# A change to a kernel

A Trainium2 kernel in raw Bass for eight cores. Each change is traced through the code before it is run; then its result is given, and at the end why.

## The inputs

From the reference program:

~~~python
kernel_name = 'mk_decoder_preln_d1_seqx_r4_b8f7da'
~~~

The reference program's inputs, by name, type and shape, before any split over the cores:

~~~text
x: float32 [8, 256, 256]
itok_S_0_31: int32 [256]
ctx_1024: float32 [8, 256, 256]
L0_attn_WQ: float32 [16, 256, 64]
L0_attn_WK: float32 [16, 256, 64]
L0_attn_WV_down: float32 [16, 256, 64]
L0_attn_WV_up: float32 [16, 64, 256]
L0_ffn_gate_w: float32 [1024, 256]
L0_ffn_up_w: float32 [1024, 256]
L0_ffn_down_w: float32 [256, 1024]
L0_ffn_s_in: float32 [1]
L0_ffn_s_in_down: float32 [1]
~~~

## The kernel

This version passes the check below. Parts that the changes do not touch are left out, as marked.

~~~python
from contextlib import ExitStack
import concourse.bass as bass
from concourse import mybir
ALU = mybir.AluOpType
ACT = mybir.ActivationFunctionType
AX = mybir.AxisListType
F32 = mybir.dt.float32
BF16 = mybir.dt.bfloat16
I32 = mybir.dt.int32
P = 128
CORES = 8
FP4_MAX = 6.0
# ... lines 13 to 19 left out
MAGIC, FLOOR = 15 / 16 * 2.0 ** 22, 1.125
ROOT, BASE = 0.43 * 2.0 ** 11, 70 * 2.0 ** 16
# ... lines 22 to 25 left out
def decoder_layer(nc, x, ctx_t, wkq, wv_down, wv_up, gate_w, up_w, down_w, out):
    S, E = out.shape
# ... lines 28 to 30 left out
    I = IC * P
# ... lines 32 to 34 left out
    HALVES = S // P
    NB_X, NB_H, NB_W = E // BLOCK, I // BLOCK, I * E // P // BLOCK
    GCOLS = HD // GROUPS
    HALF_I = I // 2
    CHUNK = I * E // P // 2
    assert (S, E, H, HALVES, EC, IC, PAIRS) == (256, 256, 16, 2, 2, 8, 8)
    with ExitStack() as stack:
        def sb(name, shape, dt=F32):
            return stack.enter_context(nc.sbuf_tensor(name, shape, dt))
        def sem(name):
            return stack.enter_context(nc.semaphore(name))
        wkq_raw = sb("wkq_raw", [P, GROUPS, 2, EC, GCOLS])
        wv_raw = sb("wv_raw", [P, EC, HD])
        wo_sb = sb("wo_sb", [P, PAIRS, E])
        ctx_sb = sb("ctx_sb", [P, L, EC, E])
# ... lines 50 to 56 stand in the diff
        minus_half = sb("minus_half", [P, HALVES])
        layer_sel = sb("layer_sel", [P, HALVES, L])
        sc = sb("sc", [P, 24])
# ... lines 60 to 64 left out
        xnT = sb("xnT", [P, EC, S])
        xs = sb("xs", [P, HALVES, E])
        res = sb("res", [P, HALVES, E])
        ln_stats = sb("ln_stats", [P, 3, HALVES, 6])
# ... lines 69 to 74 stand in the diff
        kq_prod = sb("kq_prod", [P, PAIRS, S])
        row_min = sb("row_min", [P, HALVES, H])
        row_bias = sb("row_bias", [P, HALVES, H])
# ... lines 78 to 82 left out
        xn2 = sb("xn2", [P, HALVES, E])
        xn2T = sb("xn2T", [P, HALVES, EC, P])
        xn3 = xn2
        xqT = sb("xqT", [P, HALVES, EC, P], BF16)
        hid = T0[:].rearrange("p k j s -> p (k j s)").rearrange("p (h i) -> p h i", h=HALVES)
        h_y = wv_raw
        silu_g = T1[:].rearrange("p f j s -> p (f j s)").rearrange("p (h j i) -> p h j i", h=HALVES, j=2)
        vT = sb("vT", [P, PAIRS, S])
        gateT = sb("gateT", [P, EC, I], BF16)
        upT = sb("upT", [P, EC, I], BF16)
        kq_later = kq[:].rearrange("p k n s -> p (k n s)").bitcast(BF16).rearrange("p (u f) -> p u f", u=4)
        h_m, h_q = (kq_later[:, i].rearrange("p (h i) -> p h i", h=HALVES) for i in range(2))
        hqT = kq_later[:, 2].rearrange("p (h c t) -> p h c t", h=HALVES, c=IC)
        downT = kq_later[:, 3].rearrange("p (c o) -> p c o", c=IC)
        SMALL, S8, INV = 5, 4, 3
        w_y = sb("w_y", [P, 2, CHUNK])
        w_m = sb("w_m", [P, 2, CHUNK], BF16)
        w_s = sb("w_s", [P, 3, SMALL, NB_W])
# ... lines 101 to 103 left out
        x_s = sb("x_s", [P, HALVES, SMALL, NB_X])
        h_s = sb("h_s", [P, SMALL, HALVES, NB_H])
        idx_f = sb("idx_f", [P, 3, HALVES])
        bank = [stack.enter_context(nc.psum_tensor(f"bank{i}", [P, 512], F32)) for i in range(8)]
        xnT_ps = bank[6][:].rearrange("p (c s) -> p c s", c=EC)
        qk_ps = [bank[i][:].rearrange("p (n s) -> p n s", n=2) for i in (0, 1)]
        sc_ps = [bank[i] for i in (2, 3, 4, 5)]
# ... lines 111 to 126 left out
        w_in = [sem(f"{n}_in") for n in ("gate", "up", "down")]
        wv_in, wo_in = sem("wv_in"), sem("wo_in")
        ctx_in = [sem(f"ctx_in{i}") for i in range(2)]
        stored = [sem(f"stored{h}") for h in range(HALVES)]
        rows_ready, attn_zero = sem("rows_ready"), sem("attn_zero")
        const_step, ident_done, const_done, rows_step = sem("const_step"), sem("ident_done"), sem("const_done"), sem("rows_step")
# ... lines 133 to 138 stand in the diff
        xnT_full, xnT_ready = sem("xnT_full"), sem("xnT_ready")
        layer_step = sem("layer_step")
        masks_ready = sem("masks_ready")
        qk_full, kq_ready, prod_ready, diag_full = sem("qk_full"), sem("kq_ready"), sem("prod_ready"), sem("diag_full")
# ... lines 143 to 146 left out
        bias_ready = [sem(f"bias{h}_ready") for h in range(HALVES)]
        exp_done = [sem(f"exp{h}_done") for h in range(HALVES)]
        dg_ready = sem("dg_ready")
        dg_shifted = [sem(f"dg{h}_shifted") for h in range(HALVES)]
# ... lines 151 to 153 left out
        attnT_ready = [sem(f"attnT{h}_ready") for h in range(HALVES)]
        v_full, v_copied = sem("v_full"), sem("v_copied")
        spread_full = [sem(f"spread{h}_full") for h in range(HALVES)]
# ... lines 157 to 162 left out
        amax_done, wmax_all = sem("amax_done"), sem("wmax_all")
# ... lines 164 to 169 left out
        h_m_full = [sem(f"h{h}_m_full") for h in range(HALVES)]
        w_m_ready, w_sum, w_rounded, w_clipped, w_done = sem("w_m_ready"), sem("w_sum"), sem("w_rounded"), sem("w_clipped"), sem("w_done")
        wt_full, wt_copied = sem("wt_full"), sem("wt_copied")
        xq_done = [sem(f"xq{h}_done") for h in range(HALVES)]
        xqT_full = [sem(f"xqT{h}_full") for h in range(HALVES)]
        xqT_ready = [sem(f"xqT{h}_ready") for h in range(HALVES)]
        gate_full = [sem(f"gate{h}_full") for h in range(HALVES)]
# ... lines 177 to 185 stand in the diff
        down_full = [sem(f"down{h}_full") for h in range(HALVES)]
        out_ready = [sem(f"out{h}_ready") for h in range(HALVES)]
        (GS_G, GS_U, GS_D, C_G, C_U, C_D, SC_X, R_X, SC_H, R_H,
# ... lines 189 to 191 left out
        def half_blocks(j):
            return slice(j * NB_H // 2, (j + 1) * NB_H // 2)
        def col(c):
            return sc[:, c:c + 1]
        def blocks_of(ap):
            return ap.rearrange("p (n k) -> p n k", k=BLOCK)
        def spread(ap):
            return ap.unsqueeze(2).to_broadcast([P, ap.shape[1], BLOCK])
        def flat(ap):
            return ap.rearrange("p a b -> p (a b)")
        def chunk(n, f):
            return slice(f * CHUNK, (f + 1) * CHUNK)
        def wq4(n, f):
            return ffn_raw[:, n, chunk(n, f)].bitcast(BF16)[:, 0:CHUNK]
        def heads0(u):
            m, j = divmod(u, 2)
            return slice(4 * m + j, 4 * m + 4, 2)
        def heads1(u):
            m, j = divmod(u, 2)
            return slice(8 * m + j, 8 * m + 8, 2)
        def half_rows(h):
            return slice(h * P, (h + 1) * P)
        block = stack.enter_context(nc.Block())
        @block.sync
        def _(sp):
# ... lines 217 to 226 left out
            for h in range(HALVES):
                sp.wait_ge(out_ready[h], 1)
                sp.dma_start(out[half_rows(h)], res[:, h]).then_inc(stored[h], 16)
# ... lines 230 to 232 left out
        def _(pool):
            nc.gpsimd.memset(ident[:], 0.0).then_inc(const_step, 1)
            nc.gpsimd.memset(tri_neg[:], 0.0).then_inc(const_step, 1)
# ... lines 236 to 238 left out
            nc.gpsimd.affine_select(out=ident[:], in_=ident[:], compare_op=ALU.not_equal, fill=1.0, base=0,
                                    pattern=[[-1, P]], channel_multiplier=1).then_inc(ident_done, 1)
            def rstd(i, h):
                pool.wait_ge(ln_vared[i][h], 1)
                nc.gpsimd.tensor_tensor(ln_rstd[:, i, h:h + 1], ln_var[:, i, h:h + 1], minus_half[:, 0:1], ALU.pow).then_inc(ln_ready[i][h], 1)
# ... lines 244 to 248 left out
            def find_layers():
                pool.wait_ge(x_in_done, 16)
                pool_step(nc.gpsimd.tensor_copy(idx_f[:, 0], idx_i))
                pool_step(nc.gpsimd.tensor_scalar(idx_f[:, 1], idx_f[:, 0], 0.0, float(L), ALU.is_lt, ALU.mult))
                pool_step(nc.gpsimd.tensor_tensor(idx_f[:, 2], idx_f[:, 0], idx_f[:, 1], ALU.add))
# ... lines 254 to 257 left out
            def attention_residual():
                pool.wait_ge(xn_ready[0][1], 1)
                nc.gpsimd.tensor_tensor(flat(xs[:]), flat(x_in[:]), flat(xn[:]), ALU.add).then_inc(xs_ready, 1)
            def product(k):
                pool.wait_ge(kq_ready, k + 1)
                nc.gpsimd.tensor_tensor(kq_prod[:, k], kq[:, k, 0], kq[:, k, 1], ALU.mult).then_inc(prod_ready, 1)
            def weight_quotients(w):
                pool.wait_ge(down_inv_ready, 1)
                pool.wait_ge(w_rounded, w - 1)
                n, f = CHUNKS[w]
                nb = slice(f * NB_W // 2, (f + 1) * NB_W // 2)
                nc.gpsimd.tensor_tensor(blocks_of(w_y[:, w % 2]), blocks_of(ffn_raw[:, n, chunk(n, f)]), spread(w_s[:, n, INV, nb]), ALU.mult).then_inc(w_y_ready, 1)
            def weight_round(w):
                pool.wait_ge(w_m_ready, w + 1)
                nc.gpsimd.tensor_tensor(w_y[:, w % 2], w_y[:, w % 2], w_m[:, w % 2], ALU.add).then_inc(w_sum, 1)
                pool.wait_ge(w_sum, w + 1)
                n, f = CHUNKS[w]
                nc.gpsimd.tensor_tensor(wq4(n, f), w_y[:, w % 2], w_m[:, w % 2], ALU.subtract).then_inc(w_rounded, 1)
            def weight_scale(w):
                pool.wait_ge(w_clipped, w + 1)
                n, f = CHUNKS[w]
# ... lines 279 to 302 stand in the diff
            nc.gpsimd.affine_select(out=pair_sel[:, 1:2], in_=pair_sel[:, 1:2], compare_op=ALU.is_ge, fill=1.0, base=D - 1,
                                    pattern=[[0, 1]], channel_multiplier=-1).then_inc(const_done, 1)
            pool.wait_ge(ident_done, 1)
            nc.gpsimd.tensor_copy(ident_b[:], ident[:]).then_inc(const_done, 1)
            rstd(0, 0)
            rstd(0, 1)
            find_layers()
# ... lines 310 to 346 stand in the diff
            def copy_head_rows():
                act.wait_ge(rows_step, PARTS + 1)
                nc.scalar.copy(head_rows[:], rows_f[:].unsqueeze(2).to_broadcast([PARTS * PART_ROWS, H, D])).then_inc(rows_ready, 1)
            def copy_scores0(u):
# ... lines 351 to 353 left out
                nc.scalar.copy(flat(T0[:, u % 4]), sc_ps[u % 4][:]).then_inc(sc_copied[0], 1)
            def exp0(u):
                act.wait_ge(bias_ready[0], u // 2 + 1)
                for i, h in enumerate(range(H)[heads0(u)]):
                    e = nc.scalar.activation(T0[:, u % 4, i], T0[:, u % 4, i], ACT.Exp, bias=row_bias[:, 0, h:h + 1], scale=-EXP_SCALE,
                                             accum_out=row_sum[:, 0, h:h + 1])
                e.then_inc(exp_done[0], 1)
            def copy_scores1(u):
                act.wait_ge(sc_full[1], u + 1)
                nc.scalar.copy(flat(T1[:, u]), sc_ps[u][:]).then_inc(sc_copied[1], 1)
            def exp1(u):
                act.wait_ge(bias_ready[1], u // 2 + 1)
                for i, h in enumerate(range(H)[heads1(u)]):
                    e = nc.scalar.activation(T1[:, u, i], T1[:, u, i], ACT.Exp, bias=row_bias[:, 1, h:h + 1], scale=-EXP_SCALE,
# ... lines 368 to 372 left out
            def diagonal_exp(h):
                act.wait_ge(dg_shifted[h], 1)
                nc.scalar.activation(dg_t[:, h, 2], dg_t[:, h, 1], ACT.Exp, scale=-EXP_SCALE).then_inc(dg_exp[h], 1)
            def copy_attnT(h):
                act.wait_ge(attnT_full[h], 1)
                nc.scalar.copy(attnT[:, h], attnT_ps[0:PARTS * PART_ROWS, 0:P]).then_inc(attnT_ready[h], 1)
            def copy_weights(w):
                act.wait_ge(wt_full, w + 1)
                n, f = CHUNKS[w]
                if n < 2:
                    m = nc.scalar.copy((gateT, upT)[n][:, :, f * HALF_I:(f + 1) * HALF_I], wt_ps.rearrange("p (c o) -> p c o", c=EC))
                else:
                    m = nc.scalar.copy(downT[:, :, f * P:(f + 1) * P], wt_ps.rearrange("p (i o) -> p i o", o=P))
                m.then_inc(wt_copied, 1)
            def weight_magic(w):
                act.wait_ge(w_y_ready, w + 1)
                nc.scalar.activation(w_m[:, w % 2], w_y[:, w % 2], ACT.Abs, scale=MAGIC).then_inc(w_m_full, 1)
            def x_magic(h):
                act.wait_ge(x_y_ready[h], 1)
                nc.scalar.activation(x_m[:, h], x_y[:, h], ACT.Square, scale=ROOT).then_inc(x_m_full[h], 1)
# ... lines 393 to 400 stand in the diff
            def copy_xqT(h):
                act.wait_ge(xqT_full[h], 1)
                nc.scalar.copy(flat(xqT[:, h]), xqT_ps[:, 0:E]).then_inc(xqT_ready[h], 1)
            def silu(h, j):
                act.wait_ge(gate_full[h], j + 1)
                nc.scalar.activation(silu_g[:, h, j], gate_ps[h][j][:], ACT.Silu, scale=col(C_G)).then_inc(silu_ready[h], 1)
            def copy_hqT(h, j):
                act.wait_ge(hqT_full[h], j + 1)
                half = slice(j * IC // 2, (j + 1) * IC // 2)
                nc.scalar.copy(flat(hqT[:, h, half]), hqT_ps[h][j][:, 0:HALF_I]).then_inc(hqT_ready[h], 1)
            def project(k):
                act.wait_ge(qk_full, k + 1)
                nc.scalar.mul(kq[:, k], qk_ps[k % 2], QK_SCALE).then_inc(kq_ready, 1)
            copy_tokens()
            project(0)
            copy_head_rows()
            project(1)
            copy_scores0(0)
            copy_scores0(1)
            project(2)
            project(3)
# ... lines 422 to 488 stand in the diff
                for c in range(EC):
                    m = nc.tensor.matmul(dst, w[:, c], xnT[:, c], start=(c == 0), stop=(c == EC - 1))
                return m
            def project(k):
                g, at = divmod(k * P, GCOLS)
                pe.wait_ge(wkq_in[g], 16)
                if k >= 2:
                    pe.wait_ge(kq_ready, k - 1)
                for n in range(2):
# ... lines 498 to 526 stand in the diff
                pe.wait_ge(prod_ready, k + 1)
                for h in range(HALVES):
                    m = nc.tensor.matmul(diag_ps[:, h, 2 * k:2 * k + 2], kq_prod[:, k, half_rows(h)], pair_sel[:], start=True, stop=True)
                m.then_inc(diag_full, 1)
            def value(f):
                pe.wait_ge(wv_in, 16)
                if f < 2:
                    pe.wait_ge(kq_ready, PAIRS - 1 + f)
                else:
                    pe.wait_ge(v_copied, f - 1)
                for j in range(2):
                    cols = slice((2 * f + j) * P, (2 * f + j + 1) * P)
                    m = weigh(v_ps[f % 2][:, j], wv_raw[:, :, cols])
                m.then_inc(v_full, 1)
            def spread_maxima(n):
                pe.wait_ge(amax_done, n + 1)
                nc.tensor.matmul(wmax_ps[:, n], wmax[:, 0, n:n + 1].to_broadcast([P, P]), ident[:], start=True, stop=True).then_inc(wmax_full, 1)
            def transpose_attention(h, bank7_free=None):
                pe.wait_ge(attn_ready[h], 1)
                if h == 0:
                    pe.wait_ge(wmax_all, 2)
                if bank7_free:
                    pe.wait_ge(*bank7_free)
                nc.tensor.transpose(attnT_ps[0:PARTS * PART_ROWS, 0:P], attn[:, h], ident_b[:]).then_inc(attnT_full[h], 1)
            def spread_attention(h):
                pe.wait_ge(attnT_ready[h], 1)
# ... lines 553 to 572 left out
            def transpose_xn2(h):
                pe.wait_ge(xn_ready[1][h], 1)
# ... lines 575 to 603 left out
            def transpose_x(h, bank7_free):
                pe.wait_ge(xq_done[h], 1)
                pe.wait_ge(*bank7_free)
                for c in range(EC):
                    m = nc.tensor.transpose(xqT_ps[:, c * P:(c + 1) * P], x_q[:, h, c * P:(c + 1) * P], ident_b[:])
                m.then_inc(xqT_full[h], 1)
            def gate_up(h, j):
                pe.wait_ge(xqT_ready[h], 1)
                pe.wait_ge(wt_copied, 3 + j)
                if h == 0:
                    pe.wait_ge(xn_ready[1][1], 1)
# ... lines 615 to 619 left out
                for ps, w, full in ((gate_ps, gateT, gate_full), (up_ps, upT, up_full)):
                    for c in range(EC):
                        m = nc.tensor.matmul(ps[h][j][:], xqT[:, h, c], w[:, c, j * HALF_I:(j + 1) * HALF_I], start=(c == 0), stop=(c == EC - 1))
                    m.then_inc(full[h], 1)
            def transpose_hidden(h, j, bank7_free=None):
                pe.wait_ge(hq_done[h][j], 1)
                if bank7_free:
                    pe.wait_ge(*bank7_free)
                elif h == 1:
                    pe.wait_ge(silu_ready[j], 2 - j)
                else:
                    pe.wait_ge(hid_ready[1], 2)
                for c in range(IC // 2):
                    at = (j * IC // 2 + c) * P
                    m = nc.tensor.transpose(hqT_ps[h][j][:, c * P:(c + 1) * P], h_q[:, h, at:at + P], ident_b[:])
                m.then_inc(hqT_full[h], 1)
            def down(h, j):
                pe.wait_ge(hqT_ready[h], j + 1)
                if j == 0:
                    pe.wait_ge(hid_ready[0], 2)
                    pe.wait_ge(wt_copied, len(CHUNKS))
                for c in range(j * IC // 2, (j + 1) * IC // 2):
                    m = nc.tensor.matmul(down_ps[h], hqT[:, h, c], downT[:, c], start=(c == 0), stop=(c == IC - 1))
                if j == 1:
                    m.then_inc(down_full[h], 1)
# ... lines 645 to 647 left out
            for h in range(HALVES):
                pe.wait_ge(xn_ready[0][h], 1)
# ... lines 650 to 653 left out
            pe.wait_ge(const_done, 4)
            project(0)
# ... lines 656 to 665 stand in the diff
            diagonal(2)
            diagonal(3)
            project(5)
            diagonal(4)
            project(6)
            diagonal(5)
            project(7)
# ... lines 673 to 677 left out
            scores1(0)
            spread_maxima(2)
# ... lines 680 to 693 stand in the diff
            cross(0, 1)
# ... lines 695 to 722 stand in the diff
            def step(ins):
                steps[0] += 1
                ins.then_inc(dve_step, 1)
                dve.wait_ge(dve_step, steps[0])
            def first_moments():
                for h in range(HALVES):
                    nc.vector.bn_stats(ln_stats[:, 0, h], x_in[:, h]).then_inc(ln_stat, 1)
                for h in range(HALVES):
                    dve.wait_ge(ln_stat, h + 1)
                    nc.vector.bn_aggr(ln_mv[:, 0, h], ln_stats[:, 0, h]).then_inc(ln_aggr, 1)
                for h in range(HALVES):
                    dve.wait_ge(ln_aggr, h + 1)
                    nc.vector.tensor_scalar(ln_var[:, 0, h:h + 1], ln_mv[:, 0, h, 1:2], LN_EPS, None, ALU.add).then_inc(ln_vared[0][h], 1)
            def moments(i, h, src):
                step(nc.vector.bn_stats(ln_stats[:, i, h], src))
                step(nc.vector.bn_aggr(ln_mv[:, i, h], ln_stats[:, i, h]))
                nc.vector.tensor_scalar(ln_var[:, i, h:h + 1], ln_mv[:, i, h, 1:2], LN_EPS, None, ALU.add).then_inc(ln_vared[i][h], 1)
# ... lines 740 to 745 stand in the diff
                    dve.wait_ge(sc_copied[half], u + 1)
                    nc.vector.scalar_tensor_tensor(flat(t), flat(t), 0.0, ps[:], ALU.is_equal, ALU.subtract).then_inc(t_ready[half], 1)
# ... lines 748 to 752 left out
                nc.vector.tensor_scalar(row_bias[:, half, n * m:n * m + n], row_min[:, half, n * m:n * m + n], EXP_SCALE, None, ALU.mult).then_inc(bias_ready[half], 1)
            def softmax0(m):
                at = 2 * m % 4
                softmax(0, m, [T0[:, at], T0[:, at + 1]], heads0, sc_ps[at:at + 2])
            def softmax1(m):
                softmax(1, m, [T1[:, 2 * m], T1[:, 2 * m + 1]], heads1, sc_ps[2 * m:2 * m + 2])
            def weight_amax(n):
                dve.wait_ge(w_in[n], 16)
                step(nc.vector.tensor_reduce(w_s[:, n, 0], blocks_of(ffn_raw[:, n]), AX.X, ALU.max, apply_absolute_value=True))
                nc.vector.tensor_reduce(wmax[:, 0, n:n + 1], w_s[:, n, 0], AX.X, ALU.max).then_inc(amax_done, 1)
            def weight_max(n, count):
                dve.wait_ge(wmax_full, n + count)
                nc.vector.tensor_reduce(wmax[:, 1, n:n + count], wmax_ps[:, n:n + count], AX.X, ALU.max).then_inc(wmax_all, 1)
            def weight_scales(n, count):
                dve.wait_ge(wmax_all, (n + count) // 2 + (n + count) % 2)
                cols = lambda c: sc[:, c:c + count]
                step(nc.vector.reciprocal(cols(TMP), wmax[:, 1, n:n + count]))
                step(nc.vector.tensor_scalar(cols(GS_G + n), cols(TMP), FP8_MAX * FP4_MAX, None, ALU.mult))
                nc.vector.tensor_scalar(cols(R_G + n), cols(GS_G + n), NUDGE, None, ALU.mult)
                step(nc.vector.tensor_scalar(cols(SC_G + n), cols(GS_G + n), 1.0 / FP4_MAX, None, ALU.mult))
                block_scales([w_s[:, n:n + count, i] for i in range(SMALL)], range(SC_G + n, SC_G + n + count))
            def scale_down_reciprocals():
                inv = w_s[:, 2, INV]
                nc.vector.tensor_scalar(inv, inv, col(R_D), None, ALU.mult).then_inc(down_inv_ready, 1)
            def input_scales():
                nc.vector.tensor_scalar(col(SC_X), s_in, 1.0 / FP4_MAX, None, ALU.mult)
                nc.vector.tensor_scalar(col(R_X), s_in, NUDGE, None, ALU.mult)
            def output_scales():
                rng = sc[:, C_G:C_D + 1]
                nc.vector.tensor_scalar(sc[:, C_G:C_U + 1], sc[:, GS_G:GS_U + 1], s_in, None, ALU.mult)
                step(nc.vector.tensor_scalar(col(C_D), col(GS_D), s_in_down, None, ALU.mult))
                step(nc.vector.reciprocal(rng, rng))
                step(nc.vector.tensor_scalar(col(TMP), col(C_U), s_in_down, None, ALU.mult))
                nc.vector.tensor_scalar(col(SC_H), col(TMP), 1.0 / FP4_MAX, None, ALU.mult)
                step(nc.vector.tensor_scalar(col(R_H), col(TMP), NUDGE, None, ALU.mult))
            def block_scales(small, scales):
                amax, s, t, inv, s8 = small
                safe, m = s, inv.bitcast(BF16)[:, :, 0:inv.shape[2]]
                for i, scale in enumerate(scales):
                    last = nc.vector.tensor_scalar(s[:, i], amax[:, i], col(scale), FP8_MAX, ALU.mult, ALU.min)
                step(last)
                step(nc.vector.tensor_scalar(m, s, 2.0 ** -6, 2.0 ** 20, ALU.max, ALU.mult))
                step(nc.vector.tensor_tensor(t, s, m, ALU.add))
                nc.vector.scalar_tensor_tensor(safe, t, 2.0 ** 14 + 2.0 ** -9, m, ALU.max, ALU.subtract)
                step(nc.vector.tensor_tensor(s8, t, m, ALU.subtract))
                step(nc.vector.reciprocal(inv, safe))
# ... lines 799 to 802 left out
            def floor(m):
                return nc.vector.tensor_scalar(m, m, FLOOR * MAGIC, None, ALU.max)
            def clip(q):
                return nc.vector.tensor_scalar(q, q, FP4_MAX, -FP4_MAX, ALU.min, ALU.max)
            def weight_quotients(w):
                n, f = CHUNKS[w]
                if w >= 2:
                    dve.wait_ge(w_rounded, w - 1)
                nb = slice(f * NB_W // 2, (f + 1) * NB_W // 2)
                quotients(w_y[:, w % 2], ffn_raw[:, n, chunk(n, f)], R_G + n, w_s[:, n, INV, nb]).then_inc(w_y_ready, 1)
            def weight_floor(w):
                dve.wait_ge(w_m_full, w + 1)
                floor(w_m[:, w % 2]).then_inc(w_m_ready, 1)
            def round_square(q, m, y):
                step(nc.vector.scalar_tensor_tensor(y, m, BASE, y, ALU.add, ALU.subtract))
                return nc.vector.scalar_tensor_tensor(q, m, BASE, y, ALU.add, ALU.subtract)
            def weight_clip(w):
                n, f = CHUNKS[w]
                dve.wait_ge(w_rounded, w + 1)
                clip(wq4(n, f)).then_inc(w_clipped, 1)
# ... lines 823 to 825 left out
            def shift_diagonal(h):
# ... lines 827 to 829 left out
                nc.vector.tensor_tensor(t[:, 1], t[:, 0], row_min[:, h], ALU.subtract).then_inc(dg_shifted[h], 1)
            def attention_weights(h):
# ... lines 832 to 843 left out
                step(nc.vector.tensor_copy(parts[1], t[:, 3]))
                nc.vector.tensor_tensor(parts[2], t[:, 3], parts[1], ALU.subtract).then_inc(attn_ready[h], 1)
            def scale_values(h, q):
                dve.wait_ge(spread_full[h], q + 1)
                v = vT[:, 4 * q:4 * q + 4, half_rows(h)]
                nc.vector.tensor_tensor(v, v, spread_ps[q], ALU.mult).then_inc(v_scaled[h], 1)
            def add_attention(h):
                dve.wait_ge(delta_full[h], 1)
                dve.wait_ge(xs_ready, 1)
                step(nc.vector.scalar_tensor_tensor(res[:, h], delta_ps[h], 1.0 / H, xs[:, h], ALU.mult, ALU.add))
                moments(1, h, res[:, h])
            def select_layers(h, q):
                dve.wait_ge(masks_ready, 1)
                dve.wait_ge(y_full[h], q + 1)
                for i in range(2):
                    l = 2 * q + i
                    add = nc.vector.scalar_tensor_tensor(res[:, h], y_ps[q][:, i], layer_sel[:, h, l:l + 1], res[:, h], ALU.mult, ALU.add)
                    if i == 0:
                        step(add)
                    else:
                        add.then_inc(y_taken[h], 1)
                        dve.wait_ge(y_taken[h], q + 1)
                if q == 3:
                    moments(2, h, res[:, h])
            def x_scales(h):
                dve.wait_ge(xn_ready[2][h], 1)
                small = small_of(x_s[:, h])
                step(nc.vector.tensor_reduce(small[0], blocks_of(xn3[:, h]), AX.X, ALU.max, apply_absolute_value=True))
                block_scales([t.unsqueeze(1) for t in small], [SC_X])
                quotients(x_y[:, h], xn3[:, h], R_X, small[INV]).then_inc(x_y_ready[h], 1)
            def quantise_x(h):
                dve.wait_ge(x_m_full[h], 1)
                q = x_q[:, h]
                step(round_square(q, x_m[:, h], x_y[:, h]))
                step(clip(q))
                nc.vector.tensor_tensor(blocks_of(q), blocks_of(q), spread(x_s[:, h, S8]), ALU.mult).then_inc(xq_done[h], 1)
            def hidden_product(h, j):
                dve.wait_ge(silu_ready[h], j + 1)
                dve.wait_ge(up_full[h], j + 1)
                nc.vector.tensor_tensor(hid[:, h, j * HALF_I:(j + 1) * HALF_I], silu_g[:, h, j], up_ps[h][j][:], ALU.mult).then_inc(hid_ready[h], 1)
# ... lines 884 to 907 stand in the diff
                nc.vector.scalar_tensor_tensor(res[:, h], down_ps[h], col(C_D), res[:, h], ALU.mult, ALU.add).then_inc(out_ready[h], 1)
            dve.wait_ge(x_in_done, 16)
            first_moments()
            for h in range(HALVES):
                normalise(0, h, x_in[:, h], xn[:, h])
# ... lines 913 to 916 left out
            weight_max(0, 2)
            weight_scales(0, 2)
# ... lines 919 to 996 stand in the diff
    import concourse.bacc as bacc
    from concourse.bass_utils import run_bass_kernel_spmd
    x = np.asarray(x)
    B, S, E = x.shape
# ... lines 1001 to 1020 left out
    layers = np.asarray(itok_S_0_31).astype(np.int32).reshape(S // P, P).transpose(1, 0).copy().view(np.float32)
    def by_partition(xb):
        return np.ascontiguousarray(np.concatenate([xb.reshape(S // P, P, E).transpose(1, 0, 2).reshape(P, S // P * E), scales, layers], axis=1))
# ... lines 1024 to 1027 left out
    args.append(nc.dram_tensor("out", (S, E), F32, kind="ExternalOutput").ap())
# ... lines 1029 to 1032 left out
~~~

## The check

Each version is built for the chip and then run in the instruction-level simulator with its race detector on. The run must end, and the outputs must be finite and agree with the reference within bounds. A version can fail by a data race, a semaphore race, a deadlock, NaN or inf, wrong values, a read of memory that it has not written, or a refusal by the build. The simulator fills memory that was never written with NaN and refuses most reads of bytes that still belong to an earlier tile. The race detector takes semaphore waits and drains, with what follows from them, as order. Queue order serves between TensorE's matmuls and transposes, except in the row-tile case below; on another engine it does not order a compute instruction's write after an earlier compute instruction's read, whatever the distance. It also counts as data races, when nothing orders them, two engines on one PSUM bank and 32-partition quadrant, reads included; two matmuls from different row tiles of one tiling mode into one bank and quadrant; and two Pool instructions in which different Q7 cores both read or both write the same 16 partitions, the cores being counted from each operand's start partition. A wait on an engine's compute instruction covers its earlier compute instructions. Most reads of SBUF or PSUM bytes last written under another tensor's name are refused, padding included.

## Change 1, to the kernel above

~~~diff
--- before.py
+++ after.py
@@ -50,7 +50,7 @@
         ffn_raw = sb("ffn_raw", [P, 3, I * E // P])
         ident = sb("ident", [P, P])
         ident_b = sb("ident_b", [P, P], BF16)
-        tri_neg = sb("tri_neg", [P, P], BF16)
+        tri_neg = sb("tri_neg", [P, 2 * P], BF16)
         pair_sel = sb("pair_sel", [P, 2])
         head_rows = sb("head_rows", [PARTS * PART_ROWS, H, D], BF16)
         rows_f = sb("rows_f", [PARTS * PART_ROWS, H])
@@ -69,6 +69,7 @@
         ln_mv = sb("ln_mv", [P, 3, HALVES, 2])
         ln_var = sb("ln_var", [P, 3, HALVES])
         ln_rstd = sb("ln_rstd", [P, 3, HALVES])
+        ln_shift = sb("ln_shift", [P, 3, HALVES])
         kq = sb("kq", [P, PAIRS, 2, S])
         T0 = sb("T0", [P, 4, 2, S])
         T1 = sb("T1", [P, 4, 4, P])
@@ -133,6 +134,7 @@
         ln_stat, ln_aggr = sem("ln_stat"), sem("ln_aggr")
         ln_vared = [[sem(f"ln{i}_vared{h}") for h in range(HALVES)] for i in range(3)]
         ln_ready = [[sem(f"ln{i}_ready{h}") for h in range(HALVES)] for i in range(3)]
+        ln_shifted = [[sem(f"ln{i}_shifted{h}") for h in range(HALVES)] for i in range(3)]
         xn_ready = [[sem(f"xn{i}_ready{h}") for h in range(HALVES)] for i in range(3)]
         dve_step = sem("dve_step")
         xs_ready = sem("xs_ready")
@@ -177,9 +179,6 @@
         up_full = [sem(f"up{h}_full") for h in range(HALVES)]
         silu_ready = [sem(f"silu{h}_ready") for h in range(HALVES)]
         hid_ready = [sem(f"hid{h}_ready") for h in range(HALVES)]
-        h_clipped = [sem(f"h{h}_clipped") for h in range(HALVES)]
-        h_m_ready, h_sum = sem("h_m_ready"), sem("h_sum")
-        h_rounded = [sem(f"h{h}_rounded") for h in range(HALVES)]
         hq_done = [[sem(f"hq{h}_done{j}") for j in range(2)] for h in range(HALVES)]
         hqT_full = [sem(f"hqT{h}_full") for h in range(HALVES)]
         hqT_ready = [sem(f"hqT{h}_ready") for h in range(HALVES)]
@@ -279,24 +278,13 @@
                 q = wq4(n, f)
                 nb = slice(f * NB_W // 2, (f + 1) * NB_W // 2)
                 nc.gpsimd.tensor_tensor(blocks_of(q), blocks_of(q), spread(w_s[:, n, S8, nb]), ALU.mult).then_inc(w_done, 1)
-            def hidden_round(j):
-                cols = slice(j * HALF_I, (j + 1) * HALF_I)
-                y, m = h_y[:, 0, cols], h_m[:, 0, cols]
-                pool.wait_ge(h_m_ready, j + 1)
-                nc.gpsimd.tensor_tensor(y, y, m, ALU.add).then_inc(h_sum, 1)
-                pool.wait_ge(h_sum, j + 1)
-                nc.gpsimd.tensor_tensor(h_q[:, 0, cols], y, m, ALU.subtract).then_inc(h_rounded[0], 1)
-            def hidden_scale(h, j):
-                pool.wait_ge(h_clipped[h], j + 1)
-                q = h_q[:, h, j * HALF_I:(j + 1) * HALF_I]
-                nc.gpsimd.tensor_tensor(blocks_of(q), blocks_of(q), spread(h_s[:, S8, h, half_blocks(j)]), ALU.mult).then_inc(hq_done[h][j], 1)
             nc.gpsimd.memset(rows_f[:], 0.0).then_inc(rows_step, 1)
             for i in range(PARTS):
                 pool.wait_ge(rows_step, i + 1)
                 nc.gpsimd.affine_select(out=rows_f[:], in_=rows_f[:], compare_op=ALU.not_equal, fill=1.0, base=-PART_ROWS * i,
                                         pattern=[[-1, H]], channel_multiplier=1).then_inc(rows_step, 1)
             nc.gpsimd.memset(attn[:], 0.0).then_inc(attn_zero, 1)
-            nc.gpsimd.affine_select(out=tri_neg[:], in_=tri_neg[:], compare_op=ALU.is_ge, fill=-1.0, base=0,
+            nc.gpsimd.affine_select(out=tri_neg[:, 0:P], in_=tri_neg[:, 0:P], compare_op=ALU.is_ge, fill=-1.0, base=0,
                                     pattern=[[1, P]], channel_multiplier=-1).then_inc(const_done, 1)
             nc.gpsimd.affine_select(out=pair_sel[:, 0:1], in_=pair_sel[:, 0:1], compare_op=ALU.is_ge, fill=1.0, base=-D,
                                     pattern=[[0, 1]], channel_multiplier=1).then_inc(const_done, 1)
@@ -310,37 +298,35 @@
             product(0)
             product(1)
             product(2)
+            attention_residual()
             product(3)
-            attention_residual()
             product(4)
+            weight_round(0)
             product(5)
+            weight_round(1)
             product(6)
-            weight_round(0)
             product(7)
             weight_scale(0)
-            weight_round(1)
             weight_round(2)
             weight_scale(1)
+            weight_round(3)
+            weight_scale(2)
+            weight_quotients(4)
+            weight_scale(3)
+            weight_round(4)
+            weight_quotients(5)
+            weight_scale(4)
             rstd(1, 0)
-            weight_scale(2)
-            weight_round(3)
-            weight_quotients(4)
+            weight_round(5)
             rstd(1, 1)
-            weight_quotients(5)
+            weight_scale(5)
             rstd(2, 0)
-            weight_scale(3)
             rstd(2, 1)
-            weight_round(4)
-            weight_round(5)
-            weight_scale(4)
-            weight_scale(5)
-            hidden_round(0)
-            hidden_scale(1, 0)
-            hidden_scale(0, 0)
-            hidden_round(1)
-            hidden_scale(0, 1)
         @block.scalar
         def _(act):
+            def normalise(i, h, dst):
+                act.wait_ge(ln_shifted[i][h], 1)
+                nc.scalar.activation(dst, res[:, h], ACT.Identity, bias=ln_shift[:, i, h:h + 1], scale=ln_rstd[:, i, h:h + 1]).then_inc(xn_ready[i][h], 1)
             def copy_tokens():
                 act.wait_ge(xnT_full, 1)
                 nc.scalar.copy(xnT[:], xnT_ps).then_inc(xnT_ready, 1)
@@ -393,8 +379,7 @@
             def hidden_magic(h, j):
                 act.wait_ge(h_y_ready[h], j + 1)
                 cols = slice(j * HALF_I, (j + 1) * HALF_I)
-                f, scale = ((ACT.Abs, MAGIC), (ACT.Square, ROOT))[h]
-                nc.scalar.activation(h_m[:, h, cols], h_y[:, h, cols], f, scale=scale).then_inc(h_m_full[h], 1)
+                nc.scalar.activation(h_m[:, h, cols], h_y[:, h, cols], ACT.Square, scale=ROOT).then_inc(h_m_full[h], 1)
             def copy_xn2T(h):
                 act.wait_ge(xn2T_full[h], 1)
                 nc.scalar.copy(xn2T[:, h], xn2T_ps[h]).then_inc(xn2T_ready[h], 1)
@@ -422,67 +407,71 @@
             exp0(0)
             copy_scores0(2)
             copy_scores0(3)
+            weight_magic(0)
             project(4)
+            weight_magic(1)
             project(5)
-            weight_magic(0)
+            exp0(1)
             project(6)
-            exp0(1)
+            exp0(2)
             project(7)
-            exp0(2)
             exp0(3)
             copy_scores0(4)
             copy_scores0(5)
-            weight_magic(1)
             copy_scores0(6)
             copy_value(0)
             copy_scores0(7)
+            weight_magic(2)
             exp0(4)
-            weight_magic(2)
             copy_scores1(0)
             copy_scores1(1)
+            weight_magic(3)
             exp0(5)
             copy_value(1)
             exp0(6)
             diagonal_exp(0)
             exp0(7)
             exp1(0)
+            copy_weights(0)
             copy_scores1(2)
             copy_scores1(3)
             exp1(1)
             copy_attnT(0)
             copy_value(2)
             copy_value(3)
+            weight_magic(4)
             exp1(2)
             exp1(3)
             diagonal_exp(1)
-            weight_magic(3)
-            copy_weights(0)
+            copy_weights(1)
             copy_attnT(1)
+            weight_magic(5)
+            normalise(1, 0, xn2[:, 0])
             copy_xn2T(0)
-            copy_weights(1)
-            weight_magic(4)
+            copy_weights(2)
+            normalise(1, 1, xn2[:, 1])
             copy_xn2T(1)
+            copy_weights(3)
+            normalise(2, 0, xn3[:, 0])
             x_magic(0)
-            weight_magic(5)
-            copy_weights(2)
             copy_xqT(0)
             silu(0, 0)
-            copy_weights(3)
+            silu(0, 1)
+            copy_weights(4)
+            normalise(2, 1, xn3[:, 1])
             x_magic(1)
-            silu(0, 1)
+            hidden_magic(0, 0)
+            hidden_magic(0, 1)
+            copy_weights(5)
             copy_xqT(1)
             silu(1, 0)
+            copy_hqT(0, 0)
             silu(1, 1)
-            hidden_magic(0, 0)
+            copy_hqT(0, 1)
             hidden_magic(1, 0)
-            copy_weights(4)
             hidden_magic(1, 1)
-            copy_weights(5)
-            hidden_magic(0, 1)
-            copy_hqT(0, 0)
             copy_hqT(1, 0)
             copy_hqT(1, 1)
-            copy_hqT(0, 1)
         @block.tensor
         def _(pe):
             def weigh(dst, w):
@@ -498,29 +487,31 @@
                     cols = slice(at, at + P)
                     m = weigh(qk_ps[k % 2][:, n], wkq_raw[:, g, n, :, cols])
                 m.then_inc(qk_full, 1)
+            def mask_bank(ps, rhs):
+                nc.tensor.matmul(ps, ident_b[:], rhs, start=True, stop=False)
             def scores0(m):
-                pe.wait_ge(kq_ready, 2 * m + 2)
+                banks = [sc_ps[(2 * m + j) % 4] for j in range(2)]
                 if m >= 2:
                     pe.wait_ge(t_ready[0], 2 * m - 2)
+                for ps in banks:
+                    mask_bank(ps[:], tri_neg[:].unsqueeze(1).to_broadcast([P, 2, S]))
+                pe.wait_ge(kq_ready, 2 * m + 2)
                 for i in range(2):
-                    dst = [sc_ps[(2 * m + j) % 4][:, i * S:(i + 1) * S] for j in range(2)]
                     for j in range(2):
                         rows = slice(D * j, D * j + D)
-                        nc.tensor.matmul(dst[j], kq[rows, 2 * m + i, 0, 0:P], kq[rows, 2 * m + i, 1], start=True, stop=False)
-                    for j in range(2):
-                        t = nc.tensor.matmul(dst[j][:, 0:P], ident_b[:], tri_neg[:], start=False, stop=True)
+                        t = nc.tensor.matmul(banks[j][:, i * S:(i + 1) * S], kq[rows, 2 * m + i, 0, 0:P], kq[rows, 2 * m + i, 1], start=False, stop=(i == 1))
                         if i == 1:
                             t.then_inc(sc_full[0], 1)
             def scores1(m):
                 pe.wait_ge(t_ready[0], 6 + 2 * m)
+                banks = [sc_ps[2 * m + j] for j in range(2)]
+                for ps in banks:
+                    mask_bank(ps[:], tri_neg[:, 0:P].unsqueeze(1).to_broadcast([P, 4, P]))
                 for i in range(4):
                     k = 4 * m + i
-                    dst = [sc_ps[2 * m + j][:, i * P:(i + 1) * P] for j in range(2)]
                     for j in range(2):
                         rows = slice(D * j, D * j + D)
-                        nc.tensor.matmul(dst[j], kq[rows, k, 0, P:S], kq[rows, k, 1, P:S], start=True, stop=False)
-                    for j in range(2):
-                        t = nc.tensor.matmul(dst[j], ident_b[:], tri_neg[:], start=False, stop=True)
+                        t = nc.tensor.matmul(banks[j][:, i * P:(i + 1) * P], kq[rows, k, 0, P:S], kq[rows, k, 1, P:S], start=False, stop=(i == 3))
                         if i == 3:
                             t.then_inc(sc_full[1], 1)
             def diagonal(k):
@@ -656,10 +647,10 @@
             project(1)
             project(2)
             scores0(0)
+            project(3)
             spread_maxima(0)
+            project(4)
             spread_maxima(1)
-            project(3)
-            project(4)
             scores0(1)
             diagonal(0)
             diagonal(1)
@@ -680,14 +671,15 @@
             value(1)
             scores1(1)
             value(2)
-            transpose_attention(0)
             value(3)
+            transpose_weights(0, (wmax_all, 2))
+            transpose_attention(0, (wt_copied, 1))
             spread_attention(0)
-            transpose_weights(0, (attnT_ready[0], 1))
+            transpose_weights(1, (attnT_ready[0], 1))
             project_values(0)
-            transpose_attention(1, (wt_copied, 1))
+            transpose_attention(1, (wt_copied, 2))
             spread_attention(1)
-            transpose_weights(1, (attnT_ready[1], 1))
+            transpose_weights(2, (attnT_ready[1], 1))
             transpose_xn2(0)
             project_values(1)
             cross(0, 0)
@@ -695,28 +687,27 @@
             cross(0, 2)
             transpose_xn2(1)
             cross(0, 3)
+            transpose_weights(3, (wt_copied, 3))
             cross(1, 0)
             cross(1, 1)
             cross(1, 2)
+            transpose_weights(4, (wt_copied, 4))
             cross(1, 3)
-            transpose_weights(2, (wt_copied, 2))
-            transpose_x(0, (wt_copied, 3))
-            transpose_weights(3, (xqT_ready[0], 1))
+            transpose_x(0, (wt_copied, 5))
             gate_up(0, 0)
             gate_up(0, 1)
-            transpose_x(1, (wt_copied, 4))
+            transpose_weights(5, (xqT_ready[0], 1))
+            transpose_x(1, (wt_copied, 6))
             gate_up(1, 0)
             gate_up(1, 1)
-            transpose_weights(4, (xqT_ready[1], 1))
-            transpose_weights(5, (wt_copied, 5))
-            transpose_hidden(0, 0, (wt_copied, 6))
+            transpose_hidden(0, 0, (xqT_ready[1], 1))
+            transpose_hidden(0, 1)
+            down(0, 0)
+            down(0, 1)
             transpose_hidden(1, 0)
-            down(0, 0)
             transpose_hidden(1, 1)
             down(1, 0)
-            transpose_hidden(0, 1)
             down(1, 1)
-            down(0, 1)
         @block.vector
         def _(dve):
             steps = [0]
@@ -740,6 +731,9 @@
             def normalise(i, h, src, dst):
                 dve.wait_ge(ln_ready[i][h], 1)
                 nc.vector.tensor_scalar(dst, src, ln_mv[:, i, h, 0:1], ln_rstd[:, i, h:h + 1], ALU.subtract, ALU.mult).then_inc(xn_ready[i][h], 1)
+            def shift(i, h):
+                dve.wait_ge(ln_ready[i][h], 1)
+                nc.vector.tensor_scalar(ln_shift[:, i, h:h + 1], ln_mv[:, i, h, 0:1], ln_rstd[:, i, h:h + 1], -1.0, ALU.mult, ALU.mult).then_inc(ln_shifted[i][h], 1)
             def softmax(half, m, slots, heads, banks):
                 units = range(2 * m, 2 * m + 2)
                 for u, t, ps in zip(units, slots, banks):
@@ -884,24 +878,17 @@
             def hidden_max(h):
                 dve.wait_ge(hid_ready[h], 2)
                 step(nc.vector.tensor_reduce(h_s[:, 0, h], blocks_of(hid[:, h]), AX.X, ALU.max, apply_absolute_value=True))
-            def hidden_scales():
-                block_scales([flat(h_s[:, i]).unsqueeze(1) for i in range(SMALL)], [SC_H])
+            def hidden_scales(h):
+                block_scales([h_s[:, i, h].unsqueeze(1) for i in range(SMALL)], [SC_H])
             def hidden_quotients(h, j):
                 cols = slice(j * HALF_I, (j + 1) * HALF_I)
                 quotients(h_y[:, h, cols], hid[:, h, cols], R_H, h_s[:, INV, h, half_blocks(j)]).then_inc(h_y_ready[h], 1)
-            def hidden_floor(j):
-                dve.wait_ge(h_m_full[0], j + 1)
-                floor(h_m[:, 0, j * HALF_I:(j + 1) * HALF_I]).then_inc(h_m_ready, 1)
             def hidden_round(h, j):
                 cols = slice(j * HALF_I, (j + 1) * HALF_I)
+                q = h_q[:, h, cols]
                 dve.wait_ge(h_m_full[h], j + 1)
-                round_square(h_q[:, h, cols], h_m[:, h, cols], h_y[:, h, cols]).then_inc(h_rounded[h], 1)
-            def hidden_clip(h, j):
-                dve.wait_ge(h_rounded[h], j + 1)
-                clip(h_q[:, h, j * HALF_I:(j + 1) * HALF_I]).then_inc(h_clipped[h], 1)
-            def hidden_scale(h, j):
-                dve.wait_ge(h_clipped[h], j + 1)
-                q = h_q[:, h, j * HALF_I:(j + 1) * HALF_I]
+                step(round_square(q, h_m[:, h, cols], h_y[:, h, cols]))
+                step(clip(q))
                 nc.vector.tensor_tensor(blocks_of(q), blocks_of(q), spread(h_s[:, S8, h, half_blocks(j)]), ALU.mult).then_inc(hq_done[h][j], 1)
             def add_ffn(h):
                 dve.wait_ge(down_full[h], 1)
@@ -919,78 +906,74 @@
             weight_quotients(0)
             weight_quotients(1)
             weight_floor(0)
+            weight_floor(1)
             softmax0(1)
             weight_amax(2)
             weight_clip(0)
+            weight_clip(1)
             softmax0(2)
             copy_diagonal()
-            weight_floor(1)
             weight_quotients(2)
+            weight_quotients(3)
             softmax0(3)
             shift_diagonal(0)
+            weight_floor(2)
+            weight_floor(3)
+            weight_max(2, 1)
+            weight_scales(2, 1)
+            scale_down_reciprocals()
+            weight_clip(2)
+            weight_clip(3)
             softmax1(0)
-            weight_max(2, 1)
-            weight_floor(2)
             attention_weights(0)
-            weight_quotients(3)
             softmax1(1)
-            weight_clip(1)
+            weight_floor(4)
             scale_values(0, 0)
-            weight_clip(2)
             scale_values(0, 1)
             shift_diagonal(1)
             attention_weights(1)
             add_attention(0)
+            weight_clip(4)
+            weight_floor(5)
+            shift(1, 0)
             scale_values(1, 0)
-            normalise(1, 0, res[:, 0], xn2[:, 0])
             scale_values(1, 1)
-            weight_floor(3)
-            weight_scales(2, 1)
-            scale_down_reciprocals()
+            output_scales()
             select_layers(0, 0)
             add_attention(1)
             select_layers(0, 1)
-            normalise(1, 1, res[:, 1], xn2[:, 1])
-            weight_floor(4)
+            shift(1, 1)
+            weight_clip(5)
             select_layers(0, 2)
-            output_scales()
             select_layers(0, 3)
-            weight_clip(3)
-            normalise(2, 0, res[:, 0], xn3[:, 0])
+            shift(2, 0)
+            select_layers(1, 0)
             x_scales(0)
-            select_layers(1, 0)
+            select_layers(1, 1)
             quantise_x(0)
-            select_layers(1, 1)
-            weight_floor(5)
             select_layers(1, 2)
             select_layers(1, 3)
-            normalise(2, 1, res[:, 1], xn3[:, 1])
+            hidden_product(0, 0)
+            shift(2, 1)
+            hidden_product(0, 1)
             x_scales(1)
-            hidden_product(0, 0)
+            hidden_max(0)
             quantise_x(1)
-            hidden_product(0, 1)
-            hidden_max(0)
-            weight_clip(4)
+            hidden_scales(0)
+            hidden_quotients(0, 0)
+            hidden_quotients(0, 1)
+            hidden_round(0, 0)
+            hidden_round(0, 1)
             hidden_product(1, 0)
             hidden_product(1, 1)
             hidden_max(1)
-            weight_clip(5)
-            hidden_scales()
-            hidden_quotients(0, 0)
+            hidden_scales(1)
             hidden_quotients(1, 0)
-            hidden_floor(0)
             hidden_quotients(1, 1)
             hidden_round(1, 0)
-            hidden_clip(1, 0)
-            hidden_quotients(0, 1)
-            hidden_clip(0, 0)
-            hidden_floor(1)
             hidden_round(1, 1)
-            hidden_clip(1, 1)
-            hidden_scale(1, 1)
-            hidden_clip(0, 1)
+            add_ffn(0)
             add_ffn(1)
-            add_ffn(0)
 def kernel(x, itok_S_0_31, ctx_1024, L0_attn_WQ, L0_attn_WK, L0_attn_WV_down, L0_attn_WV_up,
            L0_ffn_gate_w, L0_ffn_up_w, L0_ffn_down_w, L0_ffn_s_in, L0_ffn_s_in_down):
     import numpy as np
~~~

### Trace

1. The hunks, in the diff's order.
   - `tri_neg` widens to [P, 2P] bf16, 256 B more per partition.
   - `ln_shift` [P, 3, HALVES] and the semaphores `ln_shifted[i][h]` are added.
   - `h_clipped`, `h_m_ready`, `h_sum` and `h_rounded` go.
   - Pool: `hidden_round` and `hidden_scale` go, the `tri_neg` select is cut to columns 0:P, and the weight calls are reordered.
   - ACT: `normalise` is added, `hidden_magic` always uses Square, and the call list is reordered.
   - TensorE: `mask_bank` opens each score bank, and weight transposes move with new `bank7_free` pairs.
   - DVE: `shift` is added, `hidden_scales` goes per half, `hidden_round` absorbs clip and scale, and the list is reordered.

2. Does the wider `tri_neg` have written bytes everywhere? `memset(tri_neg[:], 0.0)` covers all 256 columns, and the select rewrites only 0:P in place. The select is still one of four `const_done` increments, with the two `pair_sel` selects and `ident_b`. TensorE waits `const_done, 4` before `project(0)`. Columns P:2P stay 0, the right mask for keys outside the diagonal block.

3. Does one mask over a bank keep the sums? `mask_bank(ps[:], ...)` uses start=True on 2×256 = 512 columns (scores1: 4×128 = 512), one bank. The Trainium skill's PSUM page says the first matmul clears the bank's bits and later ones without it add where bits are set. Every column has its bit set by the mask, so the start=False products add. j=0 always uses `banks[0]` and j=1 `banks[1]`, so the two 64-row tiles never share a bank.
   Bank reuse: m=2 waits `t_ready[0]` ≥ 2, m=3 waits ≥ 4, and scores1 waits 6 and 8. Each is the DVE read of the previous unit in that bank, which itself follows ACT's `sc_copied`. That closes.

4. Early weight chain, run by hand. DVE `weight_floor(1)` needs `w_m_full` 2, ACT's `weight_magic(1)` after `project(4)`. TensorE's `project(4)` stands before `scores0(1)` and needs `kq_ready` 3, from ACT's `project(2)`, which is earlier. DVE `weight_clip(1)` needs `w_rounded` 2, Pool's round after `product(5)`, `kq_ready` 6; ACT's `project(5)` precedes `exp0(1)`, so nothing there waits for `softmax0(2)`. These close.

5. Middle of the chain: DVE `weight_floor(3)` needs ACT `weight_magic(3)`, after `copy_scores1(1)`. That needs `scores1(0)`, whose wait `t_ready[0]` ≥ 6 is met by `softmax0(2)`, already passed. `softmax1(1)` needs `copy_scores1(3)`, which now follows `copy_weights(0)`. TensorE's `transpose_weights(0, (wmax_all, 2))` comes after `value(3)`, whose `v_copied` ≥ 2 is met by `copy_value(1)`. `wmax_all` 2 comes from `weight_max(2, 1)`, earlier on DVE. `transpose_attention(0, (wt_copied, 1))` then finds `copy_weights(0)` earlier on ACT than `copy_attnT(0)`.

6. New ACT `normalise(1, h)` reads `res[:, h]`, which DVE later overwrites in `select_layers(h, 0)`. Is that write ordered after the read? The DVE wait is `y_full[h]`, from `cross(h, 0)`, which consumes `xn2T`. ACT's `copy_xn2T(h)` follows `normalise(1, h)` in the queue and waits for the transpose of its result. `xn_ready` to transpose to copy carries the order, as far as the printed part goes; the body of `cross` is left out. `ln_rstd` from Pool reaches ACT through `ln_ready`, then DVE, then `ln_shifted`. `tensor_scalar` with a [P,1] scalar and an immediate is an ordinary DVE form, and [P,1] bias and scale are legal on ScalarE.

7. Now the `bank7_free` pairs against the ACT list, with copy numbers. `wt_copied` is incremented only by `m.then_inc(wt_copied, 1)` in `copy_weights`, so value n means the n-th such call has finished.
   - `transpose_attention(1, (wt_copied, 2))`: `copy_weights(1)` stands before `copy_attnT(1)`. Met.
   - `transpose_weights(2, (attnT_ready[1], 1))`: met by `copy_attnT(1)`.
   - `transpose_weights(3, (wt_copied, 3))`: `copy_weights(2)` precedes `normalise(1, 1)`. Met.
   - `transpose_weights(4, (wt_copied, 4))`: `copy_weights(3)` precedes `normalise(2, 0)`. Met.
   - `transpose_x(0, (wt_copied, 5))`: needs `copy_weights(4)`.

8. Where is `copy_weights(4)` in ACT's queue? The new order is `copy_weights(3)`, `normalise(2, 0)`, `x_magic(0)`, `copy_xqT(0)`, `silu(0, 0)`, `silu(0, 1)`, `copy_weights(4)`. A call before it, `copy_xqT(0)`, begins with `act.wait_ge(xqT_full[0], 1)`. The sole increment is `m.then_inc(xqT_full[h], 1)` at the end of `transpose_x(h, ...)`, after `pe.wait_ge(*bank7_free)`.
   - TensorE at `transpose_x(0)`: holds until `wt_copied` ≥ 5; the value is 4.
   - ACT at `copy_xqT(0)`: holds until `xqT_full[0]` ≥ 1; the value is 0.
   Each waits for an instruction behind the other's wait. The Trainium skill's overview gives each engine its own instruction stream, joined only through semaphores, so ACT cannot reach `copy_weights(4)` past its own wait.

9. Could the fifth count come from elsewhere? Six chunks give six printed `copy_weights` calls: 0 to 3 before `copy_xqT(0)`, 4 after `silu(0, 1)`, 5 after `hidden_magic(0, 1)`. The left-out ACT lines 418 to 421 lie in the context around `project(3)` and `exp0(0)`, far ahead of the first weight transpose, and the list's numbering leaves no extra chunk. The silus between would also wait for `gate_up(0, *)`, which stands behind `transpose_x(0)` on TensorE. The cycle stands on every schedule.

10. Remaining places, briefly. Later, `transpose_weights(5, (xqT_ready[0], 1))` and `transpose_x(1, (wt_copied, 6))` agree with `copy_weights(5)` before `copy_xqT(1)`. The hidden section's `step` calls order square, clip and scale on DVE. `normalise(2, 0)` overwrites `xn2[:, 0]` only after `select_layers(0, 3)`, hence after `cross(0, 3)` and the transpose ahead of it on TensorE.

11. Weighing: no earlier race, bad value or refusal appeared in steps 2 to 6. The wait on `wt_copied` 5 against `xqT_full[0]` is certain and does not depend on timing. The forecast is a run that stops with TensorE in `transpose_x(0)` and ACT in `copy_xqT(0)`, DVE then starving for `silu_ready[0]`.

Verdict before the run: it deadlocks (chance of passing: 3 in 100).

### Result

The version deadlocked.

~~~text
DeadlockException: Deadlock detected!
simulate(): machine quiescent with 21 timeline(s) still parked — deadlock:
  core 0 I-1105: parked on SemWait { wait: SyncWait { sync_type: semaphore, id: 226, ant_name: Some("silu0_ready"), wait_mode: sem_ge_imm, wait_value: Some(1), wait_reg: None }, receive_overhead_ns: 11 }
  core 0 I-1223: parked on SemWait { wait: SyncWait { sync_type: semaphore, id: 96, ant_name: Some("barrier_Pool_Activation_PE_DVE_SP_gather"), wait_mode: sem_ge_imm, wait_value: Some(4), wait_reg: None }, receive_overhead_ns: 8 }
  core 0 I-337: parked on SemWait { wait: SyncWait { sync_type: semaphore, id: 218, ant_name: Some("xqT0_full"), wait_mode: sem_ge_imm, wait_value: Some(1), wait_reg: None }, receive_overhead_ns: 8 }
[cut]
~~~

## Trying a fix

Steps 7 and 8 found this fault: ACT is parked on `xqT0_full` ≥ 1 in `copy_xqT(0)`, while `transpose_x(0, (wt_copied, 5))` needs the later `copy_weights(4)`. DVE's `silu0_ready` wait follows; TensorE's own line is cut. `copy_weights(4)` must precede `copy_xqT(0)`, as its transpose precedes `transpose_x(0)` on TensorE.

~~~diff
--- before.py
+++ after.py
@@ -455,8 +455,8 @@
             normalise(2, 0, xn3[:, 0])
             x_magic(0)
+            copy_weights(4)
             copy_xqT(0)
             silu(0, 0)
             silu(0, 1)
-            copy_weights(4)
             normalise(2, 1, xn3[:, 1])
             x_magic(1)
~~~

`copy_weights(4)` then waits only for `transpose_weights(4, (wt_copied, 4))`, whose count comes from `copy_weights(3)`, and for work of Pool and DVE that does not need `copy_xqT(0)`. Its release lets `transpose_x(0)` run. `copy_weights(5)` already precedes `copy_xqT(1)`, so the next pair closes. The counts and the space stay the same. The risk lies in the late waits of `gate_up`, partly left out, and in a hidden race in the reordered tail; it looks moderate. Chance of passing: 85 in 100.

The patched version passed the check.

The pass confirms that the cycle is gone and that no race, wrong value or second deadlock stood behind it in the simulator; the patched version was not run on a chip. The patch cures the fault and keeps every TensorE reordering. It gives up only the place of `copy_weights(4)` behind `silu(0, 0)` and `silu(0, 1)`.

## Why change 1 failed

The rule is that the increment which a wait needs must not stand, in its own queue, behind a wait that needs the waiting instruction's result, directly or through other engines. It follows from the printed queues and waits. The kernel before the change kept it with `transpose_x(0, (wt_copied, 3))`, whose third count, `copy_weights(2)`, stood ahead of `copy_xqT(0)`. The Trainium skill's page on debugging hangs lists unsatisfiable waits as a cause, so a chip would hang too (not run).

The trace in hindsight. The forecast was right, and steps 7 and 8 decided it. Step 9 is false in one clause: "The left-out ACT lines 418 to 421". Those lines are printed; they are `copy_scores0(0)`, `copy_scores0(1)`, `project(2)` and `project(3)`, and none calls `copy_weights`. The step's conclusion stands, since the ACT list is printed whole and holds six `copy_weights` calls. Step 6 rests partly on the left-out body of `cross`, as it says. The pass of the patched version bears out, for the simulator, that no race, bad value or refusal lay in what steps 2 to 6 examined.

To carry over. When calls are reordered on engines joined by counting semaphores, count for each wait which increment supplies its value, and check that this increment does not stand, in its own queue, behind a wait that needs the waiting instruction's result, directly or through other engines.
